# A change to a kernel

A Trainium2 kernel in raw Bass. Each change is traced through the code before it is run; then its result is given, and at the end why.

## The inputs

From the reference program:

~~~python
kernel_name = 'mk_xattn_ffn_d2_seqx_r8_8129e5'
~~~

The reference program's inputs, by name, type and shape:

~~~text
x: float32 [4, 256, 128]
ctx_1024: float32 [4, 512, 128]
mask_1x1xSxS2_ik0: int32 [1, 1, 256, 512]
L0_xattn_Wv: float32 [128, 128]
L0_xattn_Wk: float32 [128, 128]
L0_xattn_Wq: float32 [128, 128]
L0_xattn_Wo: float32 [128, 128]
L0_xattn_bo: float32 [128]
L0_ffn_attn_mask: bool [512, 512]
L0_ffn_Wg: float32 [128, 16]
L0_ffn_Wq: float32 [16, 128, 64]
L0_ffn_bq: float32 [16, 64]
L0_ffn_Wkv: float32 [16, 128, 128]
L0_ffn_bkv: float32 [16, 128]
L0_ffn_Wo: float32 [16, 64, 128]
L0_ffn_bo: float32 [128]
L0_ffn_ln_g: float32 [128]
L0_ffn_ln_b: float32 [128]
L1_xattn_w_q: float32 [128, 128]
L1_xattn_b_q: float32 [128]
L1_xattn_w_k: float32 [128, 128]
L1_xattn_b_k: float32 [128]
L1_xattn_w_v: float32 [128, 128]
L1_xattn_b_v: float32 [128]
L1_xattn_w_o: float32 [128, 128]
L1_xattn_b_o: float32 [128]
L1_ffn_w1: float32 [512, 128]
L1_ffn_conv_w: float32 [512, 1, 3]
L1_ffn_conv_b: float32 [512]
L1_ffn_w2: float32 [128, 512]
~~~

## The kernel

This version passes the check below. Parts that the changes do not touch are left out, as marked.

~~~python
import concourse.bass as bass
from concourse import mybir
from contextlib import ExitStack
B, S, D = 4, 256, 128
SK = 512
H, DH = 16, 8
HID = 512
QT, KT, CH = S // 128, SK // 128, HID // 128
HG = 4
NJ = H // HG
EPS = 1e-5
SCALES = (D ** -0.5, DH ** -0.5)
ROUND = 12582912.0
MASK_MAX, MASK_EXP = -1e30, -3e38
BLOCKS = [(0, 0), (0, 1), (0, 2), (1, 0), (0, 3), (1, 1), (1, 2), (1, 3)]
NB = len(BLOCKS)
AT_BLOCK = {lb: k for k, lb in enumerate(BLOCKS)}
UNITS = NB * NJ
STEPS = UNITS * KT
LEAD = 3
PER_BLOCK = NJ * KT
NST = 3
NM = 3
NP = 4
def schedule():
    at = {}
    def add(step, *task):
        at.setdefault(round(2 * step), []).append(task)
    for k, (layer, b) in enumerate(BLOCKS):
        s = PER_BLOCK * k - 28
        old = AT_BLOCK.get((layer, b - 2))
        free = PER_BLOCK * (old + 1) if old is not None else -99
        if layer == 0:
            add(s, "stats", k, 0)
        add(s + 1, "proj_k", k, 0)
        add(s + 1, "split_k", k, 0)
        if layer == 0:
            add(s + 1, "norm", k, 0)
        add(s + 2, "proj_k", k, 1)
        add(s + 2, "split_k", k, 1)
        if layer == 0:
            add(s + 2.5, "x_t", k, 0)
        add(s + 3, "write_k", k, 0)
        if layer == 0:
            add(s + 3.5, "proj_q", k, 0)
            add(s + 3.5, "split_q", k, 0)
            add(s + 4, "write_q", k, 0)
            add(s + 4, "add_bo", k, 0)
        add(max(s + 5, free + 1), "proj_v", k, 0)
        add(max(s + 6, free + 2), "proj_v", k, 1)
# ... lines 51 to 53 left out
        e = PER_BLOCK * (k + 1)
        add(e + 1.5, "out_t", k, 0)
        add(e + 2, "out_t", k, 1)
        add(e + 3.5, "heads_t", k, 0)
        add(e + 4.5, "proj_o", k, 0)
# ... lines 59 to 74 left out
        else:
# ... lines 76 to 83 left out
            add(e + 11, "tap", k, 1)
            add(e + 11, "conv", k, 0)
            add(e + 11.5, "conv", k, 1)
            add(e + 12, "conv", k, 2)
            add(e + 12.5, "conv", k, 3)
            add(e + 12.5, "silu", k, 0)
            add(e + 13.5, "silu", k, 1)
            add(e + 14.5, "hid_t", k, 0)
            add(e + 15, "hid_t", k, 1)
            add(e + 15, "max_h", k, 0)
            add(e + 15.5, "max_h", k, 1)
            add(e + 16, "scale_h", k, 0)
            add(e + 16, "round_h", k, 0)
            add(e + 16.5, "round_h", k, 1)
            add(e + 17, "hq_t", k, 0)
            add(e + 17.5, "hq_t", k, 1)
            add(e + 18.5, "down", k, 0)
            add(e + 19, "store", k, 0)
    for u in range(UNITS):
        add(KT * (u - LEAD + 1), "split_max", u, 0)
        add(KT * (u - LEAD + 1) + 2, "max_t", u, 0)
    add(-20.5, "load_rest", 0, 0)
    add(-23, "clear", 0, 0)
    add(-6, "clear", 1, 0)
    add(-20, "mask", 0, 0)
    add(-19, "weight_mean", 0, 0)
    add(-18, "quant_w", 0, 0)
    return at
TASKS = schedule()
FIRST, LAST = min(TASKS), max(max(TASKS), 2 * STEPS)
ORDER = [task for half in range(FIRST, LAST + 1) for task in TASKS.get(half, [])]
JOBS = ("proj_k", "x_t", "proj_q", "proj_v", "out_t", "heads_t", "proj_o", "xq_t", "spread_scale", "up",
        "hid_t", "hq_t", "down", "max_t", "weight_mean")
JOB = {task: n for n, task in enumerate(t for t in ORDER if t[0] in JOBS)}
NTH = {}
for _task in ORDER:
    NTH[_task] = sum(1 for t in NTH if t[0] == _task[0])
def build(nc, x, ctxT, projT, rows, cols, mask, maskT, w1T, conv, w2T, out):
    f32, bf16, i32 = mybir.dt.float32, mybir.dt.bfloat16, mybir.dt.int32
    ALU = mybir.AluOpType
    ACT = mybir.ActivationFunctionType
    X = mybir.AxisListType.X
    BO0, GAMMA, BETA, BO1, BV1 = range(5)
    k_scratch = nc.dram_tensor("k_scratch", [NB, 6, 128, SK], bf16).ap()
    q_scratch = nc.dram_tensor("q_scratch", [NB, 6, 128, S], bf16).ap()
    es = ExitStack()
    with es:
        def sb(name, shape, dt=f32):
            return es.enter_context(nc.sbuf_tensor(name, shape, dt))
        def sem(name):
            return es.enter_context(nc.semaphore(name))
        res = sb("res", [128, B, QT, D])
        ctx_sb = sb("ctx_sb", [128, B, SK])
        proj = sb("proj", [128, 8, D])
        rows_sb = sb("rows_sb", [128, 5, D])
        cols_sb = sb("cols_sb", [128, 2])
        mask_i = sb("mask_i", [128, QT, SK], i32)
        maskT_i = sb("maskT_i", [128, KT, S], i32)
        w1_sb = sb("w1_sb", [128, HID])
        w2_sb = sb("w2_sb", [128, CH, D])
# ... lines 144 to 151 left out
        qst = [[sb(f"qst{l}{i}", [128, H, S], bf16) for i in range(2)] for l in range(2)]
        vst = [[sb(f"vst{l}{i}", [128, KT, H, 32]) for i in range(2)] for l in range(2)]
        mask_max = sb("mask_max", [128, QT, SK])
        mask_exp = sb("mask_exp", [128, KT, 2, S], bf16)
# ... lines 156 to 161 left out
        q_parts = sb("q_parts", [128, 3, S], bf16)
        row_max = [sb(f"row_max{i}", [128, QT, HG]) for i in range(2)]
        max_parts = [sb(f"max_parts{i}", [128, QT, 2, HG], bf16) for i in range(2)]
        max_rows = [sb(f"max_rows{i}", [2 * HG, S], bf16) for i in range(2)]
        probs = [sb(f"probs{i}", [128, HG, S]) for i in range(NP)]
        o_raw = sb("o_raw", [128, NJ, S])
        inv_den = sb("inv_den", [128, QT, NJ, HG])
        o_heads = sb("o_heads", [128, QT, H, DH])
        o_t = sb("o_t", [128, S])
# ... lines 171 to 185 left out
        a_scale = sb("a_scale", [128, QT])
        a_back = sb("a_back", [128, QT])
        a_tmp = sb("a_tmp", [128, QT, D])
        a_q = sb("a_q", [128, QT, D], bf16)
        back_diag = sb("back_diag", [128, QT, 128])
        a_t = sb("a_t", [128, S], bf16)
        back_rows = sb("back_rows", [128, S])
        hid = sb("hid", [128, CH, S + 2])
        y = sb("y", [128, CH, S])
        w_tmp = y[:, 0:2, :].rearrange("p c s -> p (c s)")
        tanh_y = sb("tanh_y", [128, CH, S])
        h_max = sb("h_max", [128, QT])
        h_inv = sb("h_inv", [128, QT])
        h_scale = sb("h_scale", [128, QT])
        h_back = sb("h_back", [128, QT])
        h_tmp = sb("h_tmp", [128, QT, HID])
        h_q = sb("h_q", [128, QT, HID], bf16)
        h_t = sb("h_t", [128, QT, CH, 128], bf16)
        y_out = sb("y_out", [128, QT, D])
        st = [es.enter_context(nc.psum_tensor(f"st{i}", [128, 2, S], f32)) for i in range(NST)]
        sm = [es.enter_context(nc.psum_tensor(f"sm{i}", [128, SK], f32)) for i in range(2)]
        pv = es.enter_context(nc.psum_tensor("pv", [128, 2, S], f32))
        sides = [es.enter_context(nc.psum_tensor(f"side{i}", [128, 512], f32)) for i in range(2)]
        sides16 = [a[:, :].bitcast(bf16) for a in sides]
        x_in = [sem(f"x_in{i}") for i in range(2)]
        ctx_in = [sem(f"ctx_in{i}") for i in range(2)]
        proj_in = [sem(f"proj_in{i}") for i in range(2)]
        small_in = sem("small_in")
        mask_in = sem("mask_in")
        ffn_in = sem("ffn_in")
        k_written, q_written = sem("k_written"), sem("q_written")
        kq_read = [sem(f"kq_read{k}") for k in range(NB)]
        max_placed = [sem(f"max_placed{i}") for i in range(2)]
        stored = sem("stored")
        id_set, ones_set, minus16_set, hid_set = (
            sem(n) for n in ("id_set", "ones_set", "minus16_set", "hid_set"))
        k_ones = [sem(f"k_ones{i}") for i in range(4)]
        q_zeros = sem("q_zeros")
        v_set = [[sem(f"v_set{l}{i}") for i in range(2)] for l in range(2)]
        sm_filled, max_taken = sem("sm_filled"), sem("max_taken")
        st_filled, exp_done, pv_done, pv_emptied = (sem(n) for n in ("st_filled", "exp_done", "pv_done", "pv_emptied"))
        max_split = sem("max_split")
        filled = sem("filled")
        emptied = [sem(f"emptied{i}") for i in range(2)]
        def wait_emptied(eng, task):
            eng.wait_ge(emptied[JOB[task] % 2], JOB[task] // 2 + 1)
        k_split, q_split = sem("k_split"), sem("q_split")
        stats_done, rstd_done, norm_done = sem("stats_done"), sem("rstd_done"), sem("norm_done")
# ... lines 234 to 240 left out
        def res_writers(eng, k, t):
            layer, b = BLOCKS[k]
            if t == 0 and layer == 0:
                eng.wait_ge(x_in[min(b, 1)], 16)
            elif t == 1:
                wait_emptied(eng, ("proj_o", k, 0))
            else:
                eng.wait_ge(ffn0_added, b + 1)
        def k_split_aps(t):
            cut = slice(S * t, S * t + S)
            return k_f[:, cut], k_rest[:, cut], [k_parts[:, i, cut] for i in range(3)]
        def q_split_aps():
            return q_f[:, :], q_rest[:, :], [q_parts[:, i, :] for i in range(3)]
        def norm_target(k, t):
            layer, _ = BLOCKS[k]
            return xq[layer] if t == 0 else (z if layer == 0 else xf)
        block = es.enter_context(nc.Block())
        @block.sync
        def _(sp):
            sp.dma_start(proj[:, 0:2, :], projT[:, 0:2, :]).then_inc(proj_in[0], 16)
            sp.dma_start(ctx_sb[:, 0:1, :], ctxT[0:1].rearrange("b d k -> d b k")).then_inc(ctx_in[0], 16)
            sp.wait_ge(minus16_set, 2)
            def place_minus_ones(layer, i):
                for upper in range(2):
                    sp.dma_start(kst[layer][i][64 * upper + 48:64 * upper + 64, :, :], minus16[:, :]).then_inc(k_ones[2 * layer + i], 16)
            def place_zeros(layer, i, done):
                for upper in range(2):
                    sp.dma_start(qst[layer][i][64 * upper + 48:64 * upper + 64, 8 * upper:8 * upper + 8, :], zeros16[:, :]).then_inc(done, 16)
            place_minus_ones(0, 0)
            sp.dma_start(proj[:, 2:8, :], projT[:, 2:8, :]).then_inc(proj_in[1], 16)
            sp.dma_start(mask_i[:, :, :], mask.rearrange("(t p) k -> p t k", p=128)).then_inc(mask_in, 16)
            sp.dma_start(maskT_i[:, :, :], maskT.rearrange("(t p) q -> p t q", p=128)).then_inc(mask_in, 16)
            place_zeros(0, 0, kq_read[0])
            sp.dma_start(w1_sb[:, :], w1T).then_inc(ffn_in, 16)
            sp.dma_start(w2_sb[:, :, :], w2T.rearrange("(c p) n -> p c n", p=128)).then_inc(ffn_in, 16)
            for half in range(FIRST, LAST + 1):
                for task in TASKS.get(half, []):
                    kind, k, t = task
                    if kind == "load_rest":
                        sp.dma_start(rows_sb[:, :, :], rows.partition_broadcast(128)).then_inc(small_in, 16)
                        sp.dma_start(res[:, 1:B, :, :].rearrange("p b t d -> p (b t) d"),
                                     x[1:B].rearrange("b (t p) d -> p (b t) d", p=128)).then_inc(x_in[1], 16)
                        sp.dma_start(ctx_sb[:, 1:B, :], ctxT[1:B].rearrange("b d k -> d b k")).then_inc(ctx_in[1], 16)
                        sp.dma_start(cols_sb[:, :], cols).then_inc(small_in, 16)
                        sp.dma_start(conv_sb[:, :, :], conv.rearrange("(c p) n -> p c n", p=128)).then_inc(small_in, 16)
                        for layer, i in ((0, 1), (1, 0), (1, 1)):
                            place_minus_ones(layer, i)
                            place_zeros(layer, i, kq_read[AT_BLOCK[(layer, i)]])
                    elif kind == "write_k":
                        sp.wait_ge(k_split, NTH[("split_k", k, 1)] + 1)
                        for lo, n in ((0, 3), (3, 2), (5, 1)):
                            sp.dma_start(k_scratch[k, lo:lo + n].rearrange("p r c -> r p c"), k_parts[:, 0:n, :]).then_inc(k_written, 16)
                    elif kind == "write_q":
                        wait_emptied(sp, ("proj_q", k, 0))
                        for part, (lo, n) in enumerate(((0, 3), (3, 2), (5, 1))):
                            if part:
                                sp.wait_ge(q_split, 2 * NTH[("split_q", k, 0)] + part)
                            sp.dma_start(q_scratch[k, lo:lo + n].rearrange("p r c -> r p c"),
                                         q_parts[:, part:part + 1, :].broadcast_to([128, n, S])).then_inc(q_written, 16)
                    elif kind == "read_k":
                        layer, b = BLOCKS[k]
                        old = AT_BLOCK.get((layer, b - 2))
                        if old is not None:
                            sp.wait_ge(st_filled, 2 * PER_BLOCK * (old + 1))
# ... lines 305 to 319 left out
                    elif kind == "max_t":
                        layer, b = BLOCKS[k // NJ]
                        j = k % NJ
                        wait_emptied(sp, task)
                        for part in range(2):
                            row = 64 * (HG * j // 8) + 6 * DH + part
                            sp.dma_start(qst[layer][b % 2][row:row + 1, HG * j:HG * j + HG, :],
                                         max_rows[k % 2][HG * part:HG * part + HG, :]).then_inc(max_placed[k % 2], 16)
                    elif kind == "store":
                        _, b = BLOCKS[k]
# ... lines 330 to 333 left out
        def _(pool):
            chain = [0]
            def link(ins):
                chain[0] += 1
                ins.then_inc(g_step, 1)
                pool.wait_ge(g_step, chain[0])
# ... lines 340 to 351 left out
            def clear_q(layer, i, upper):
                other = qst[layer][i][64 * (1 - upper):64 * (1 - upper) + 64, 8 * upper:8 * upper + 8, :]
                nc.gpsimd.memset(other.rearrange("p h c -> p (h c)").bitcast(f32), 0.0).then_inc(q_zeros, 1)
                pool.wait_ge(q_zeros, 4 * layer + 2 * i + upper + 1)
            def clear_v(layer, i):
                link(nc.gpsimd.memset(vst[layer][i][:, :, :, :].rearrange("p t h d -> p (t h d)"), 0.0))
                nc.gpsimd.memset(vst[layer][i][:, :, :, DH:DH + 1], 1.0).then_inc(v_set[layer][i], 1)
                pool.wait_ge(v_set[layer][i], 1)
            clear_q(0, 0, 0)
            clear_q(0, 0, 1)
            for half in range(FIRST, LAST + 1):
                for task in TASKS.get(half, []):
                    kind, k, t = task
                    if kind == "split_k" and k > 0:
# ... lines 366 to 369 left out
                        nc.gpsimd.tensor_tensor(parts[2], rest, parts[1], ALU.subtract).then_inc(k_split, 1)
                    elif kind == "split_q" and k > 0:
                        wait_emptied(pool, ("proj_q", k, 0))
                        n = 2 * NTH[task]
# ... lines 374 to 377 left out
                        nc.gpsimd.tensor_tensor(parts[2], rest, parts[1], ALU.subtract).then_inc(q_split, 1)
                    elif kind == "clear":
                        for i in (range(1, 2) if k == 0 else range(2)):
                            clear_v(k, i)
# ... lines 382 to 385 left out
                    elif kind == "split_max":
                        pool.wait_ge(max_taken, 8 * (k + 1))
                        if k >= 2:
                            pool.wait_ge(filled, JOB[("max_t", k - 2, 0)] + 1)
                        link(nc.gpsimd.tensor_copy(max_parts[k % 2][:, :, 0, :], row_max[k % 2][:, :, :]))
                        nc.gpsimd.tensor_tensor(max_parts[k % 2][:, :, 1, :], row_max[k % 2][:, :, :],
                                                max_parts[k % 2][:, :, 0, :], ALU.subtract).then_inc(max_split, 1)
                    elif kind == "stats":
                        pool.wait_ge(stats_done, NTH[task] + 1)
                        link(nc.gpsimd.tensor_scalar(var_eps[NTH[task] % NM][:, :], moments[NTH[task] % NM][:, :, 1], EPS, None, ALU.add))
                        nc.gpsimd.tensor_tensor(rstd[NTH[task] % NM][:, :], var_eps[NTH[task] % NM][:, :], neghalf[:, :], ALU.pow).then_inc(rstd_done, 1)
                    elif kind == "norm" and t == 2:
                        layer, b = BLOCKS[k]
                        pool.wait_ge(norm_done, NTH[task] + 1)
                        gamma = rows_sb[:, GAMMA:GAMMA + 1, :].broadcast_to([128, QT, D])
                        beta = rows_sb[:, BETA:BETA + 1, :].broadcast_to([128, QT, D])
                        link(nc.gpsimd.tensor_tensor(z[:, :, :], z[:, :, :], gamma, ALU.mult))
                        link(nc.gpsimd.tensor_tensor(z[:, :, :], z[:, :, :], beta, ALU.add))
                        nc.gpsimd.tensor_tensor(res[:, b, :, :], res[:, b, :, :], z[:, :, :], ALU.add).then_inc(ffn0_added, 1)
                    elif kind == "add_bo":
                        layer, b = BLOCKS[k]
                        if NTH[task] == 0:
                            pool.wait_ge(small_in, 48)
                        pool.wait_ge(norm_done, NTH[("norm", k, 0)] + 1)
                        bo = rows_sb[:, (BO0, BO1)[layer]:(BO0, BO1)[layer] + 1, :].broadcast_to([128, QT, D])
                        nc.gpsimd.tensor_tensor(res[:, b, :, :], res[:, b, :, :], bo, ALU.add).then_inc(bo_added, 1)
        @block.scalar
        def _(act):
            act.dma_start(res[:, 0, :, :], x[0].rearrange("(t p) d -> p t d", p=128)).then_inc(x_in[0], 16)
            for half in range(FIRST, LAST + 1):
                step, odd = half // 2, half % 2
                if odd and step >= KT and step % KT == 0 and step // KT <= UNITS:
                    u = step // KT - 1
                    act.wait_ge(pv_done, KT * (u + 1))
                    if u >= NJ and u % NJ == 0:
                        act.wait_ge(filled, JOB[("out_t", u // NJ - 1, 1)] + 1)
                    nc.scalar.activation(o_raw[:, u % NJ, :], pv[:, u % 2, :], ACT.Copy).then_inc(pv_emptied, 1)
                if 0 <= step < STEPS:
                    layer, _b = BLOCKS[step // PER_BLOCK]
                    act.wait_ge(st_filled, half + 1)
                    if step >= NP and not odd:
                        act.wait_ge(pv_done, step - NP + 1)
                    nc.scalar.activation(probs[step % NP][:, 2 * odd:2 * odd + 2, :], st[half % NST][:, :, :], ACT.Exp,
                                         scale=SCALES[layer]).then_inc(exp_done, 1)
                for task in TASKS.get(half, []):
                    kind, k, t = task
                    if task in JOB:
                        bank = JOB[task] % 2
                        side, side16 = sides[bank], sides16[bank]
                    if kind in ("proj_k", "x_t", "proj_q", "proj_v", "heads_t", "xq_t", "spread_scale", "hid_t", "hq_t", "max_t"):
                        act.wait_ge(filled, JOB[task] + 1)
                    if kind == "proj_k":
                        layer, b = BLOCKS[k]
                        if NTH[task] >= 2:
                            act.wait_ge(k_split, 2 * (NTH[task] // 2))
                            act.wait_ge(k_written, 48 * (NTH[task] // 2))
                        elif layer == 1:
                            act.wait_ge(small_in, 48)
                        src, _rest, parts = k_split_aps(t)
                        for dst in (parts[0], src):
                            if layer == 0:
                                ins = nc.scalar.activation(dst, side[:, 0:S], ACT.Copy)
                            else:
                                ins = nc.scalar.activation(dst, side[:, 0:S], ACT.Identity, bias=cols_sb[:, 1:2])
                        ins.then_inc(emptied[bank], 1)
                    elif kind == "proj_q":
                        layer, b = BLOCKS[k]
                        if NTH[task]:
                            act.wait_ge(q_split, 2 * NTH[task])
                            act.wait_ge(q_written, 48 * NTH[task])
                        for dst in (q_parts[:, 0, :], q_f[:, :]):
                            if layer == 0:
                                ins = nc.scalar.activation(dst, side[:, 0:S], ACT.Copy)
                            else:
                                ins = nc.scalar.activation(dst, side[:, 0:S], ACT.Identity, bias=cols_sb[:, 0:1])
                        ins.then_inc(emptied[bank], 1)
                    elif kind == "proj_v":
                        layer, b = BLOCKS[k]
                        old = AT_BLOCK.get((layer, b - 2))
                        if old is not None:
                            act.wait_ge(pv_done, PER_BLOCK * (old + 1))
                        if old is None:
                            act.wait_ge(v_set[layer][b], 1)
                        nc.scalar.activation(vst[layer][b % 2][:, 2 * t:2 * t + 2, :, 0:DH],
                                             side[:, 0:S].rearrange("p (t h d) -> p t h d", t=2, h=H), ACT.Copy).then_inc(emptied[bank], 1)
                    elif kind == "x_t":
                        nc.scalar.activation(x_t[:, :], side[:, 0:S], ACT.Copy).then_inc(emptied[bank], 1)
                    elif kind == "heads_t":
                        nc.scalar.activation(o_t[:, :], side[:, 0:S], ACT.Copy).then_inc(emptied[bank], 1)
                    elif kind == "xq_t":
                        nc.scalar.activation(a_t[:, :], side16[:, 0:S], ACT.Copy).then_inc(emptied[bank], 1)
                    elif kind == "spread_scale":
                        nc.scalar.activation(back_rows[:, :], side[:, 0:S], ACT.Copy).then_inc(emptied[bank], 1)
                    elif kind == "hq_t":
                        nc.scalar.activation(h_t[:, t, :, :].rearrange("p c n -> p (c n)"), side16[:, 0:HID], ACT.Copy).then_inc(emptied[bank], 1)
                    elif kind == "max_t":
                        if k >= 2:
                            act.wait_ge(max_placed[k % 2], 32 * (k // 2))
                        nc.scalar.activation(max_rows[k % 2][:, :], side16[0:2 * HG, 0:S], ACT.Copy).then_inc(emptied[bank], 1)
                    elif kind == "tap":
                        wait_emptied(act, ("up", k, t))
                        if NTH[task] >= 2:
                            act.wait_ge(filled, JOB[[q for q in JOB if q[0] == "hid_t"][2 * (NTH[task] // 2) - 1]] + 1)
                        if NTH[task] == 0:
                            act.wait_ge(small_in, 48)
                        for c in (2 * t, 2 * t + 1):
                            nc.scalar.activation(y[:, c, :], hid[:, c, 1:S + 1], ACT.Identity, bias=conv_sb[:, c, 3:4],
                                                 scale=conv_sb[:, c, 1:2]).then_inc(tapped, 1)
                    elif kind == "silu":
                        act.wait_ge(conved, 2 * NTH[task] + 2)
                        nc.scalar.activation(tanh_y[:, 2 * t:2 * t + 2, :], y[:, 2 * t:2 * t + 2, :], ACT.Tanh, scale=0.5).then_inc(tanhed, 1)
                    elif kind == "hid_t":
                        if NTH[task] >= QT:
                            act.wait_ge(h_quant, NTH[task] - QT + 1)
                        nc.scalar.activation(h_tmp[:, t, :], side[:, :], ACT.Copy).then_inc(emptied[bank], 1)
        @block.vector
        def _(dve):
            chain = [0]
            def link(ins):
                chain[0] += 1
                ins.then_inc(v_step, 1)
                dve.wait_ge(v_step, chain[0])
            link(nc.vector.memset(vst[0][0][:, :, :, :].rearrange("p t h d -> p (t h d)"), 0.0))
            nc.vector.memset(vst[0][0][:, :, :, DH:DH + 1], 1.0).then_inc(v_set[0][0], 1)
            for half in range(FIRST, LAST + 1):
                count = half + 8 * LEAD
# ... lines 512 to 526 left out
                for task in TASKS.get(half, []):
# ... lines 528 to 547 left out
                    elif kind == "norm":
# ... lines 549 to 552 left out
                        if t == 0:
                            before = [q for q in JOB if q[0] == "x_t" and BLOCKS[q[1]][0] == layer and NTH[q] < NTH[("x_t", k, 0)]]
                            if before:
                                dve.wait_ge(filled, JOB[before[-1]] + 1)
                        if layer == 0 and t == 1 and b:
                            dve.wait_ge(ffn0_added, b)
# ... lines 559 to 562 left out
                    elif kind == "out_t":
                        dve.wait_ge(filled, JOB[task] + 1)
                        if NTH[task] >= QT and t == 0:
                            dve.wait_ge(filled, JOB[[q for q in JOB if q[0] == "heads_t"][NTH[task] // QT - 1]] + 1)
                        o_nat = side[:, :].rearrange("p (j g c) -> p j g c", j=NJ, g=HG)
                        link(nc.vector.reciprocal(inv_den[:, t, :, :], o_nat[:, :, :, DH]))
# ... lines 569 to 572 left out
                    elif kind == "proj_o":
                        layer, b = BLOCKS[k]
                        dve.wait_ge(filled, JOB[task] + 1)
                        dve.wait_ge(bo_added, NTH[("add_bo", k, 0)] + 1)
                        flat = res[:, b, :, :].rearrange("p t d -> p (t d)")
                        nc.vector.tensor_tensor(flat, side[:, 0:S], flat, ALU.add).then_inc(emptied[bank], 1)
                    elif kind == "weight_mean":
                        dve.wait_ge(ffn_in, 32)
                        nc.vector.tensor_reduce(w_sum[:, 0:1], w1_sb[:, :], X, ALU.add, apply_absolute_value=True).then_inc(w_summed, 1)
                        nc.vector.tensor_reduce(w_sum[:, 1:2], w2_sb[:, :, :].rearrange("p c n -> p (c n)"), X, ALU.add,
                                                apply_absolute_value=True).then_inc(w_summed, 1)
                        dve.wait_ge(filled, JOB[task] + 1)
                        nc.vector.tensor_scalar(w_mean[:, :], side[:, 0:2], 1.0 / (D * HID), EPS, ALU.mult, ALU.max).then_inc(emptied[bank], 1)
                        wait_emptied(dve, task)
# ... lines 587 to 624 left out
                    elif kind == "round_x":
                        if NTH[task]:
                            dve.wait_ge(filled, JOB[[q for q in JOB if q[0] == "xq_t"][NTH[task] - 1]] + 1)
                        for i in range(QT):
                            ins = nc.vector.tensor_scalar(a_tmp[:, i, :], xf[:, i, :], a_scale[:, i:i + 1], ROUND, ALU.mult, ALU.add)
                        link(ins)
                        nc.vector.tensor_scalar(a_q[:, :, :], a_tmp[:, :, :], ROUND, None, ALU.subtract).then_inc(x_quant, 1)
                    elif kind == "back_x":
                        if NTH[task]:
                            dve.wait_ge(filled, JOB[[q for q in JOB if q[0] == "spread_scale"][NTH[task] - 1]] + 1)
                        for i in range(QT):
                            ins = nc.vector.tensor_scalar(back_diag[:, i, :], id32[:, :], a_back[:, i:i + 1], None, ALU.mult)
                        ins.then_inc(x_backed, 1)
                    elif kind == "up":
                        dve.wait_ge(filled, JOB[task] + 1)
                        if t == 0:
                            wait_emptied(dve, ("spread_scale", k, 0))
# ... lines 642 to 668 left out
                    elif kind == "round_h":
                        if NTH[task] >= QT:
                            dve.wait_ge(filled, JOB[[q for q in JOB if q[0] == "hq_t"][NTH[task] - QT]] + 1)
                        link(nc.vector.tensor_scalar(h_tmp[:, t, :], h_tmp[:, t, :], h_scale[:, t:t + 1], ROUND, ALU.mult, ALU.add))
                        nc.vector.tensor_scalar(h_q[:, t, :], h_tmp[:, t, :], ROUND, None, ALU.subtract).then_inc(h_quant, 1)
                    elif kind == "down":
                        _, b = BLOCKS[k]
                        dve.wait_ge(filled, JOB[task] + 1)
                        if NTH[task]:
                            dve.wait_ge(stored, 16 * NTH[task])
                        for i in range(QT):
                            ins = nc.vector.scalar_tensor_tensor(y_out[:, i, :], side[:, 128 * i:128 * i + 128], h_back[:, i:i + 1],
                                                                 res[:, b, i, :], ALU.mult, ALU.add)
                        ins.then_inc(emptied[bank], 1)
        @block.tensor
        def _(pe):
            def scores_t(n):
                step, odd = n // 2, n % 2
                k, j, kt = step // PER_BLOCK, step // KT % NJ, step % KT
                layer, b = BLOCKS[k]
                ks, qs, u = kst[layer][b % 2], qst[layer][b % 2], step // KT
                if kt == 0 and not odd:
                    pe.wait_ge(max_placed[u % 2], 32 * (u // 2 + 1))
                if n >= NST:
                    pe.wait_ge(exp_done, n - NST + 1)
                if layer == 1:
                    if n == 2 * PER_BLOCK * AT_BLOCK[(1, 0)]:
                        pe.wait_ge(mask_set, 3)
                    nc.tensor.matmul(st[n % NST][:, :, :], id16[:, :], mask_exp[:, kt, :, :], start=True, stop=False)
                for g in range(2):
                    h = HG * j + 2 * odd + g
                    ins = nc.tensor.matmul(st[n % NST][:, g, :], ks[:, h % 8, 128 * kt:128 * kt + 128], qs[:, h, :],
                                           start=layer == 0, stop=layer == 0 or g == 1)
                ins.then_inc(st_filled, 1)
            def scores(u, n):
                k, j, t, g = u // NJ, u % NJ, n // HG, n % HG
                layer, b = BLOCKS[k]
                count = 8 * u + n
                if j == 0 and n == 0:
                    pe.wait_ge(kq_read[k], 96)
                    if b < 2:
                        pe.wait_ge(k_ones[2 * layer + b], 32)
                        pe.wait_ge(q_zeros, 4 * layer + 2 * b + 2)
                if count >= 2:
                    pe.wait_ge(max_taken, count - 1)
                h = HG * j + g
                nc.tensor.matmul(sm[count % 2][:, :], qst[layer][b % 2][:, h, 128 * t:128 * t + 128],
                                 kst[layer][b % 2][:, h % 8, :], start=True, stop=True).then_inc(sm_filled, 1)
            def weighted(step):
                k, j, kt = step // PER_BLOCK, step // KT % NJ, step % KT
                layer, b = BLOCKS[k]
                if step % PER_BLOCK == 0:
                    wait_emptied(pe, ("proj_v", k, 0))
                    wait_emptied(pe, ("proj_v", k, 1))
                u = step // KT
                if kt == 0 and u >= 2:
                    pe.wait_ge(pv_emptied, u - 1)
                pe.wait_ge(exp_done, 2 * step + 2)
                for g in range(HG):
                    ins = nc.tensor.matmul(pv[32 * g:32 * g + 32, u % 2, :], vst[layer][b % 2][:, kt, HG * j + g, :],
                                           probs[step % NP][:, g, :], start=kt == 0, stop=kt == KT - 1)
                ins.then_inc(pv_done, 1)
            def job(task):
                kind, k, t = task
                n = JOB[task]
                side, side16 = sides[n % 2], sides16[n % 2]
                if n >= 2:
                    pe.wait_ge(emptied[n % 2], n // 2)
                if kind == "proj_k":
                    layer, b = BLOCKS[k]
                    if k == 0 and t == 0:
                        pe.wait_ge(proj_in[0], 16)
                    elif layer == 1 and b == 0 and t == 0:
                        pe.wait_ge(proj_in[1], 16)
                    pe.wait_ge(ctx_in[min(b, 1)], 16)
                    ins = nc.tensor.matmul(side[:, 0:S], proj[:, 4 * layer + 1, :], ctx_sb[:, b, S * t:S * t + S], start=True, stop=True)
                elif kind == "proj_v":
                    layer, b = BLOCKS[k]
                    if k == 0 and t == 0:
                        pe.wait_ge(proj_in[1], 16)
                    if layer == 1 and b == 0 and t == 0:
                        pe.wait_ge(small_in, 48)
                    for i in range(2):
                        sl, kt = side[:, 128 * i:128 * i + 128], 2 * t + i
                        ins = nc.tensor.matmul(sl, ctx_sb[:, b, 128 * kt:128 * kt + 128], proj[:, 4 * layer + 2, :],
                                               start=True, stop=layer == 0)
                        if layer == 1:
                            ins = nc.tensor.matmul(sl, ones[0:1, :], rows_sb[0:1, BV1, :], start=False, stop=True)
                elif kind == "x_t":
                    layer, b = BLOCKS[k]
# ... lines 759 to 761 left out
                    for i in range(QT):
                        ins = nc.tensor.transpose(side[:, 128 * i:128 * i + 128], xq[layer][:, i, :], id32[:, :])
                elif kind == "proj_q":
                    layer, b = BLOCKS[k]
                    wait_emptied(pe, ("x_t", k, 0))
                    ins = nc.tensor.matmul(side[:, 0:S], proj[:, 4 * layer, :], x_t[:, :], start=True, stop=True)
                elif kind == "max_t":
                    pe.wait_ge(max_split, k + 1)
                    for i in range(QT):
                        ins = nc.tensor.transpose(side16[0:2 * HG, 128 * i:128 * i + 128],
                                                  max_parts[k % 2][:, i, :, :].rearrange("p a g -> p (a g)"), id16[:, :])
                elif kind == "out_t":
                    pe.wait_ge(pv_emptied, NJ * (k + 1))
                    for j in range(NJ):
                        ins = nc.tensor.transpose(side[:, 128 * j:128 * j + 128], o_raw[:, j, 128 * t:128 * t + 128], id32[:, :])
                elif kind == "heads_t":
                    wait_emptied(pe, ("out_t", k, 1))
                    for i in range(QT):
                        ins = nc.tensor.transpose(side[:, 128 * i:128 * i + 128],
                                                  o_heads[:, i, :, :].rearrange("p h d -> p (h d)"), id32[:, :])
                elif kind == "proj_o":
                    layer, b = BLOCKS[k]
                    wait_emptied(pe, ("heads_t", k, 0))
                    for i in range(QT):
                        ins = nc.tensor.matmul(side[:, 128 * i:128 * i + 128], o_t[:, 128 * i:128 * i + 128],
                                               proj[:, 4 * layer + 3, :], start=True, stop=True)
                elif kind == "weight_mean":
                    pe.wait_ge(w_summed, 2)
                    pe.wait_ge(ones_set, 1)
                    ins = nc.tensor.matmul(side[:, 0:2], ones[:, :], w_sum[:, :], start=True, stop=True)
                elif kind == "xq_t":
                    pe.wait_ge(x_quant, NTH[task] + 1)
                    for i in range(QT):
                        ins = nc.tensor.transpose(side16[:, 128 * i:128 * i + 128], a_q[:, i, :], id16[:, :])
                elif kind == "spread_scale":
                    pe.wait_ge(x_backed, NTH[task] + 1)
                    ins = nc.tensor.matmul(side[:, 0:S], ones[:, :], back_diag[:, :, :].rearrange("p t s -> p (t s)"),
                                           start=True, stop=True)
                elif kind == "up":
# ... lines 801 to 804 left out
                    for i in range(2):
                        c = 2 * t + i
                        ins = nc.tensor.matmul(side[:, S * i:S * i + S], w1_q[:, 128 * c:128 * c + 128], a_t[:, :],
                                               start=True, stop=True)
                elif kind == "hid_t":
                    pe.wait_ge(silued, NTH[("silu", k, 1)] + 1)
                    for c in range(CH):
                        ins = nc.tensor.transpose(side[:, 128 * c:128 * c + 128], y[:, c, 128 * t:128 * t + 128], id32[:, :])
                elif kind == "hq_t":
                    pe.wait_ge(h_quant, NTH[("round_h", k, t)] + 1)
                    for c in range(CH):
                        ins = nc.tensor.transpose(side16[:, 128 * c:128 * c + 128], h_q[:, t, 128 * c:128 * c + 128], id16[:, :])
                elif kind == "down":
                    wait_emptied(pe, ("hq_t", k, 1))
                    for i in range(QT):
                        for c in range(CH):
                            ins = nc.tensor.matmul(side[:, 128 * i:128 * i + 128], h_t[:, i, c, :], w2_q[:, c, :],
                                                   start=c == 0, stop=c == CH - 1)
                ins.then_inc(filled, 1)
            for half in range(FIRST, LAST + 1):
                if 0 <= half + 2 < 2 * STEPS:
                    scores_t(half + 2)
                count = half + 8 * LEAD
                if 0 <= count < 8 * UNITS:
                    scores(count // 8, count % 8)
                for task in TASKS.get(half, []):
                    if task in JOB:
                        job(task)
                if half % 2 == 0 and 0 <= half // 2 - 1 < STEPS:
                    weighted(half // 2 - 1)
def kernel(**inputs):
    import numpy as np
    import concourse.bacc as bacc
    from concourse.bass_utils import run_bass_kernel_spmd
    a = {name: np.asarray(value) for name, value in inputs.items()}
    by_dim = np.arange(D).reshape(H, DH).T.reshape(-1)
    arrays = {
        "x": a["x"],
        "ctxT": a["ctx_1024"].transpose(0, 2, 1),
        "projT": np.stack([
            a["L0_xattn_Wq"][by_dim].T, a["L0_xattn_Wk"][by_dim].T, a["L0_xattn_Wv"].T, a["L0_xattn_Wo"].T,
            a["L1_xattn_w_q"][by_dim].T, a["L1_xattn_w_k"][by_dim].T, a["L1_xattn_w_v"].T, a["L1_xattn_w_o"].T], axis=1),
        "rows": np.stack([a["L0_xattn_bo"], a["L0_ffn_ln_g"], a["L0_ffn_ln_b"], a["L1_xattn_b_o"], a["L1_xattn_b_v"]]),
        "cols": np.stack([a["L1_xattn_b_q"][by_dim], a["L1_xattn_b_k"][by_dim]], axis=1),
        "mask": a["mask_1x1xSxS2_ik0"][0, 0],
        "maskT": a["mask_1x1xSxS2_ik0"][0, 0].T,
        "w1T": a["L1_ffn_w1"].T,
        "conv": np.concatenate([a["L1_ffn_conv_w"][:, 0, :], a["L1_ffn_conv_b"][:, None]], axis=1),
        "w2T": a["L1_ffn_w2"].T,
    }
    arrays = {name: np.ascontiguousarray(value) for name, value in arrays.items()}
    nc = bacc.Bacc("TRN2", target_bir_lowering=False, num_devices=1)
    aps = [nc.dram_tensor(name, value.shape, mybir.dt.from_np(value.dtype), kind="ExternalInput").ap()
           for name, value in arrays.items()]
    out = nc.dram_tensor("out", (B, S, D), mybir.dt.float32, kind="ExternalOutput").ap()
    build(nc, *aps, out)
    result = run_bass_kernel_spmd(nc, [arrays], core_ids=[0])
    return result.results[0]["out"]
~~~

## The check

Each version is built for the chip and then run in the instruction-level simulator with its race detector on. The run must end, and the outputs must be finite and agree with the reference within bounds. A version can fail by a data race, a semaphore race, a deadlock, NaN or inf, wrong values, a read of memory that it has not written, or a refusal by the build. The simulator fills memory that was never written with NaN and refuses most reads of bytes that still belong to an earlier tile. The race detector takes semaphore waits and drains, with what follows from them, as order. Queue order serves between TensorE's matmuls and transposes, except in the row-tile case below; on another engine it does not order a compute instruction's write after an earlier compute instruction's read, whatever the distance. It also counts as data races, when nothing orders them, two engines on one PSUM bank and 32-partition quadrant, reads included; two matmuls from different row tiles of one tiling mode into one bank and quadrant; and two Pool instructions in which different Q7 cores both read or both write the same 16 partitions, the cores being counted from each operand's start partition. A wait on an engine's compute instruction covers its earlier compute instructions. Most reads of SBUF or PSUM bytes last written under another tensor's name are refused, padding included.

## Change 1, to the kernel above

~~~diff
--- before.py
+++ after.py
@@ -26,6 +26,8 @@
     at = {}
     def add(step, *task):
         at.setdefault(round(2 * step), []).append(task)
+    add(-26, "clear", 0, 0)
+    add(-26, "clear", 1, 0)
     for k, (layer, b) in enumerate(BLOCKS):
         s = PER_BLOCK * k - 28
         old = AT_BLOCK.get((layer, b - 2))
@@ -102,9 +104,8 @@
     for u in range(UNITS):
         add(KT * (u - LEAD + 1), "split_max", u, 0)
         add(KT * (u - LEAD + 1) + 2, "max_t", u, 0)
+    add(-24.5, "load_ctx", 0, 0)
     add(-20.5, "load_rest", 0, 0)
-    add(-23, "clear", 0, 0)
-    add(-6, "clear", 1, 0)
     add(-20, "mask", 0, 0)
     add(-19, "weight_mean", 0, 0)
     add(-18, "quant_w", 0, 0)
@@ -271,16 +272,17 @@
             sp.dma_start(mask_i[:, :, :], mask.rearrange("(t p) k -> p t k", p=128)).then_inc(mask_in, 16)
             sp.dma_start(maskT_i[:, :, :], maskT.rearrange("(t p) q -> p t q", p=128)).then_inc(mask_in, 16)
             place_zeros(0, 0, kq_read[0])
+            sp.dma_start(res[:, 1:B, :, :].rearrange("p b t d -> p (b t) d"),
+                         x[1:B].rearrange("b (t p) d -> p (b t) d", p=128)).then_inc(x_in[1], 16)
             sp.dma_start(w1_sb[:, :], w1T).then_inc(ffn_in, 16)
             sp.dma_start(w2_sb[:, :, :], w2T.rearrange("(c p) n -> p c n", p=128)).then_inc(ffn_in, 16)
             for half in range(FIRST, LAST + 1):
                 for task in TASKS.get(half, []):
                     kind, k, t = task
-                    if kind == "load_rest":
+                    if kind == "load_ctx":
+                        sp.dma_start(ctx_sb[:, 1:B, :], ctxT[1:B].rearrange("b d k -> d b k")).then_inc(ctx_in[1], 16)
                         sp.dma_start(rows_sb[:, :, :], rows.partition_broadcast(128)).then_inc(small_in, 16)
-                        sp.dma_start(res[:, 1:B, :, :].rearrange("p b t d -> p (b t) d"),
-                                     x[1:B].rearrange("b (t p) d -> p (b t) d", p=128)).then_inc(x_in[1], 16)
-                        sp.dma_start(ctx_sb[:, 1:B, :], ctxT[1:B].rearrange("b d k -> d b k")).then_inc(ctx_in[1], 16)
+                    elif kind == "load_rest":
                         sp.dma_start(cols_sb[:, :], cols).then_inc(small_in, 16)
                         sp.dma_start(conv_sb[:, :, :], conv.rearrange("(c p) n -> p c n", p=128)).then_inc(small_in, 16)
                         for layer, i in ((0, 1), (1, 0), (1, 1)):
@@ -414,12 +416,6 @@
             act.dma_start(res[:, 0, :, :], x[0].rearrange("(t p) d -> p t d", p=128)).then_inc(x_in[0], 16)
             for half in range(FIRST, LAST + 1):
                 step, odd = half // 2, half % 2
-                if odd and step >= KT and step % KT == 0 and step // KT <= UNITS:
-                    u = step // KT - 1
-                    act.wait_ge(pv_done, KT * (u + 1))
-                    if u >= NJ and u % NJ == 0:
-                        act.wait_ge(filled, JOB[("out_t", u // NJ - 1, 1)] + 1)
-                    nc.scalar.activation(o_raw[:, u % NJ, :], pv[:, u % 2, :], ACT.Copy).then_inc(pv_emptied, 1)
                 if 0 <= step < STEPS:
                     layer, _b = BLOCKS[step // PER_BLOCK]
                     act.wait_ge(st_filled, half + 1)
@@ -427,6 +423,12 @@
                         act.wait_ge(pv_done, step - NP + 1)
                     nc.scalar.activation(probs[step % NP][:, 2 * odd:2 * odd + 2, :], st[half % NST][:, :, :], ACT.Exp,
                                          scale=SCALES[layer]).then_inc(exp_done, 1)
+                if odd and step >= KT and step % KT == 0 and step // KT <= UNITS:
+                    u = step // KT - 1
+                    act.wait_ge(pv_done, KT * (u + 1))
+                    if u >= NJ and u % NJ == 0:
+                        act.wait_ge(filled, JOB[("out_t", u // NJ - 1, 1)] + 1)
+                    nc.scalar.activation(o_raw[:, u % NJ, :], pv[:, u % 2, :], ACT.Copy).then_inc(pv_emptied, 1)
                 for task in TASKS.get(half, []):
                     kind, k, t = task
                     if task in JOB:
~~~

### Trace

1. Hunks in order.
- `schedule`: both "clear" tasks move from -23 and -6 to -26, added before the block loop. These touch vst, qst, v_set, q_zeros.
- `schedule`: a new "load_ctx" task at -24.5.
- sync, before the loop: the DMA into `res[:, 1:B]` on x_in[1] comes earlier.
- sync, in the loop: ctx_sb[1:B] on ctx_in[1] and rows_sb on small_in move to load_ctx. cols, conv and the minus-one/zero placing stay in load_rest.
- scalar: the pv to o_raw copy, with its pv_done and filled waits, moves from before the Exp of the same half to after it. This touches pv, o_raw, pv_emptied, exp_done.

2. Clears. Do numbers shift? "clear" is not in JOBS, so JOB keeps its values, and NTH counts only its own kind. Pool still runs k=0 before k=1. `clear_q` waits `q_zeros >= 4*layer+2*i+upper+1` after each increment, giving 1..8 in order if the left-out lines call it in that order. The clear lines are partly left out.

3. Do the earlier memsets meet DMAs? `place_zeros` writes partitions 64*upper+48..+63, heads 8*upper..+7. `clear_q` writes partitions 64*(1-upper)..+63 for those heads. For upper=0 that is 48..63 against 64..127, so they are disjoint. vst[1] has its first other writer in proj_v, behind `act.wait_ge(v_set[layer][b], 1)`. Pool waits only on its own semaphores in the printed part of a clear, so moving it ahead of add_bo adds no cycle.

4. Loads. small_in still gets rows, cols and conv: 3*16=48. The printed waits all ask for 48, so no partial count is trusted. Pool's add_bo for k=0 (-24) waits 48, and SP supplies the last 32 in load_rest at -20.5, as in the passing schedule. The SP items between are write_q(0) and possibly a read; add_bo increments only bo_added, which the printed SP lines do not wait on.

5. The early `res[:, 1:B]` DMA: batch 0 is loaded separately by ACT, so the bytes are disjoint. `res_writers` waits `x_in[min(b, 1)]` at 16. ctx_sb readers wait `ctx_in[min(b, 1)]`. Both hold.

6. ACT move, liveness. Take u=0: step=4, half H=9. The Exp of half 9 needs st_filled >= 10, from scores_t(9) in PE iteration 7. Nothing up to there waits for the copy of u=0, because `pe.wait_ge(pv_emptied, u - 1)` first asks for 1 at u=2. No cycle. For the last, u=31: step=128, half 257, no Exp runs and the copy is unchanged. o_raw reuse for u=4 still waits for out_t.

7. probs reuse: the odd Exp at step 4 writes probs[0] heads 2..3. The even half 8 waited `pv_done >= step - NP + 1` = 1, which covers weighted(0). This does not depend on the moved block.

8. pv itself. Its shape is [128, 2, 256] fp32, or 2048 bytes per partition: exactly one bank. So pv[:,0,:] and pv[:,1,:] share a bank in every quadrant. The Trainium skill's PSUM page says two engines on one bank and quadrant at once collide even at disjoint columns, a ScalarE read against a TensorE write included. What keeps the copy of unit u away from the matmuls of unit u+1?

9. Unit 0 by hand. The ACT copy waits pv_done >= 4 and reads pv[:,0,:]. PE's next pv writer is weighted(4), issued in iteration half 10, u=1, writing pv[:,1,:]. Its waits are `pe.wait_ge(exp_done, 2 * step + 2)` = 10, and no pv_emptied wait since u >= 2 fails. exp_done reaches 10 with the Exp of half 9. Before the change the copy stood ahead of that Exp, so the wait covered it. Now the copy follows it, so exp_done=10 says nothing about the copy.

10. Can another wait cover it? In iteration 10 scores_t(12) waits exp_done >= 10, also before the copy. scores wait max_taken, counted from the row-max side, not this copy. max_t jobs fall on halves congruent to 4 mod 8, so none lies at half 9 or 10 to carry an emptied increment issued by ACT after the copy. The left-out schedule lines could add a job for some units, but hardly for every one.

11. Middle trip, u=1: the copy at half 17 reads pv[:,1,:]. weighted(8) waits pv_emptied >= 1, which is the copy of unit 0, and exp_done >= 18, the Exp now ahead of the copy. It writes pv[:,0,:] in the same bank. Unordered again, and the pattern repeats through u=30. The data halves are disjoint and pv_emptied guards reuse of the same half; only the bank is unguarded.

12. Weighing: the loads, probs and o_raw close on printed lines, the clears only in part. The pv bank has a TensorE write and a ScalarE read with no order between them, first at weighted(4) against the copy of unit 0. The forecast is a data race by PSUM bank conflict.

Verdict before the run: it fails with a data race (chance of passing: 4 in 100).

### Result

The version failed with a data race.

~~~text
PsumBankConflict: PSUM bank conflict (core 0): PE WRITE(pv) and the earlier Activation READ(pv) both use PSUM bank 5, partitions 0-31, and nothing orders them: the earlier instruction is Activation instruction #33 and engine PE is only synchronized with Activation instructions through #32.
Prior Instruction I-851 : ACT Activation wait:S[pv_done]>=4 out=[dt.float32@o_raw_set:[[1024, 128], [1, 256]]] in=[dt.float32@pv_set:[[512, 128], [1, 256]], 0, 1, 0] func=ActivationFunctionType.Copy  update:S[pv_emptied]++1
Current Instruction I-3361 :  PE Matmult wait:S[exp_done]>=10 out=[dt.float32@pv_set+256:[[512, 32], [1, 256]]] in=[dt.float32@probs0_set:[[1024, 128], [1, 256]], dt.float32@vst00_set+128:[[2048, 128], [1, 32]]] start_tensor_calc=True stop_tensor_calc=False tile_size=(128, 32) tile_position=(0, 0) 
~~~

## Trying a fix

Steps 9 and 11 found this: `exp_done` >= 10 reaches Activation #32, the Exp, while #33 is the `pv` copy in bank 5. A repair can order every copy before the next unit's first matmul. Waiting for `pv_emptied` >= u supplies that and keeps the Exp first.

~~~diff
--- before.py
+++ after.py
@@ -724,6 +724,6 @@
                     wait_emptied(pe, ("proj_v", k, 1))
                 u = step // KT
-                if kt == 0 and u >= 2:
-                    pe.wait_ge(pv_emptied, u - 1)
+                if kt == 0 and u >= 1:
+                    pe.wait_ge(pv_emptied, u)
                 pe.wait_ge(exp_done, 2 * step + 2)
                 for g in range(HG):
~~~

Unit u now starts only after copy u - 1, so both halves of the `pv` bank are covered. The new risk is a deadlock: unit u waits in PE half 8u + 2, the copy runs in ACT half 8u + 1, and its `pv_done` >= 4u comes from PE half 8u. Its `out_t` wait is also met earlier, so no cycle appears. What remains is a fault that the first one hid, perhaps in the left-out clear lines. Chance of passing: 90 in 100.

The patched version passed the check.

The pass confirms the `pv` cure: the copies and the next unit's matmuls are now ordered, with the Exp still first. It also shows that the moved clears and loads hold in the check; the patched version was not run on a chip. It gives up any overlap of a copy with the next unit's matmuls, which the shared bank forbids anyway. Putting the copy back ahead of the Exp would also restore order, but undo that move.

## Why change 1 failed

The deciding rule is that bank and quadrant count, not bytes. It is in the check, and the Trainium skill's PSUM page measures ScalarE reads against TensorE writes on disjoint columns: an error status and mostly wrong read data. Before the change the copy stood ahead of the Exp on ACT, and a wait on an engine's compute instruction covers its earlier compute instructions.

On a chip the results would be at risk whenever the two accesses overlap; this version was not run there.

The trace in hindsight. The forecast was right, and step 9 decided it. Recounted: `scores_t(12)` waits 12-3+1 = 10, `weighted(4)` falls on half 10 and waits 10, and max_t falls on halves 8m+4. Step 10 leaned on left-out schedule lines and guessed with "hardly for every one". It also passed over a printed job: `proj_k` of block 2 falls on half 10, ahead of `weighted(4)`. Its `emptied` wait asks only for the job two before it, on the printed lines the max_t of half -4, so it does not cover the copy. The message settles that doubt for unit 0. Step 11's "repeats through u=30" stays likely, since the report names only the first pair. Steps 2 and 10 also rested on left-out lines for the clears and for max_taken. The patched version keeps every moved clear and load as the change left them, and it passed, so no second fault showed.

To carry over. When an instruction is moved past one that increments a semaphore, list the waits on that semaphore elsewhere that also covered the moved instruction. For PSUM, check them per bank and quadrant, since two halves of a tensor may share one bank.
